# Selective state-space layer with low-rank adapters and gated experts

A Trainium2 kernel in raw Bass, and a series of changes to it. Each change is traced through the code, then its result is given.

The kernel walks eight groups of 256 tokens, and in each group eight channel blocks of four units, with all five engines stepping through the same slots. In each slot the tensor engine fills PSUM banks `dBx`, `yp` and `jb`, the vector engine scans the states into `h`, the pool engine multiplies them by `Cb`, and the scalar engine computes step sizes, decays and PSUM copies. Small jobs listed in `JOBS`, `FIRST`, `SIXTH` and `FINAL` are placed in the slots and handle projections, adapters, gating and the expert output of the same and neighbouring groups. Most jobs signal `full[name]` when their matmuls end and `taken[name]` when their result has been read out, and `tenant` keeps, for each job bank, the waits that release its last user. The output goes through the two halves of `obuf`, whose stores by the sync engine are counted in `out_done`.

## The inputs

The reference program's inputs, by name, type and shape:

~~~text
x: float32 [32, 64, 1024]
itok_B_0_15: int32 [32]
itok_B_6_15: int32 [32]
L0_cond_W: float32 [1024, 1024]
L0_cond_lora_A: float32 [16, 1024, 16]
L0_cond_lora_B: float32 [16, 16, 1024]
L0_attn_A_log: float32 [1024, 16]
L0_attn_D: float32 [1024]
L0_attn_x_proj_w: float32 [64, 1024]
L0_attn_dt_proj_w: float32 [1024, 32]
L0_attn_dt_proj_b: float32 [1024]
L0_cond2_base_weight: float32 [1024, 1024]
L0_cond2_base_bias: float32 [1024]
L0_cond2_lora_A_w: float32 [32, 16, 1024]
L0_cond2_lora_B_w: float32 [32, 1024, 16]
L0_ffn_router_w: float32 [4, 1024]
L0_ffn_A: float32 [4, 16, 1024]
L0_ffn_B: float32 [4, 1024, 16]
~~~

## The kernel

This version passes the check below. Parts that the changes do not touch are left out, as marked.

~~~python
import concourse.bass as bass
from concourse import mybir
from contextlib import ExitStack
P = 128
BATCHES, STEPS, D = 32, 64, 1024
R = 16
GROUPS = 8
GB_ = BATCHES // GROUPS
T = GB_ * STEPS
TT = T // P
K = D // P
DTR = 32
E = 4
EM = E * R
HS = R // 2
UNIT = HS * P
UNITS = 4
LAG = 3
Q = 32
NQ = T // Q
ROWS = 3 * Q
NDA, NH, NHC, NDT = 2, 2, 4, 4
PARTS = ((0, 0), (0, 1), (1, 0))
LORA2_SCALE = 16.0 / 16.0 ** 0.5
OF_PREVIOUS = {"x1T", "FB", "A2T", "mid", "h2T", "mid2", "rank", "gate", "gm", "out"}
NXRES = 3
OF_NEXT = {"cond", "xproj", "Bst"}
OF_AFTER_NEXT = {"xT", "GAs", "xr"}
def job(name, i, bank, ks=None, ahead=None):
    if ahead is None:
        ahead = -1 if name in OF_PREVIOUS else 1 if name in OF_NEXT else 2 if name in OF_AFTER_NEXT else 0
    return name, i, bank, ks, ahead
JOBS = {
# ... lines 34 to 66 left out
FIRST = {
# ... lines 68 to 97 left out
    (7, 2): [job("cond", 0, "A", (4, 8), 2), job("stack", 9, "Y")],
    (7, 3): [job("cond", 1, "A", (0, 1), 2)],
}
SIXTH = {at: [q for q in JOBS[at] if q[4] < 2] for at in JOBS}
FINAL = {at: [q for q in JOBS[at] if q[4] < 1 and not (q[0] == "dtz" and q[1] >= K // 2) and not (q[0] == "stack" and q[1] >= K)]
         for at in JOBS}
for _at, _q in (((4, 1), job("x1T", 0, "A", ahead=0)), ((4, 3), job("A2T", 0, "A", ahead=0)), ((5, 1), job("FB", 0, "A", ahead=0)),
                ((5, 2), job("x1T", 1, "A", ahead=0)), ((7, 0), job("x1T", 2, "B", ahead=0)), ((7, 0), job("mid", 0, "A", (0, 2), 0)),
                ((7, 1), job("mid", 0, "A", (2, 4), 0)), ((7, 2), job("mid", 0, "A", (4, 6), 0))):
    FINAL[_at].append(_q)
LATE_ON_ACT = {"Bst", "FB", "GAs", "cond", "dtz", "h2T", "mid2", "out", "stack", "x1T", "xT", "xproj"}
LATE_ON_DVE = {"A2T", "FB", "GAs", "cond", "dtz", "gate", "h2T", "rank"}
DTX = {(0, 0): 2, (0, 1): 3, (1, 3): 4, (2, 1): 5, (3, 3): 6, (4, 2): 7, (6, 3): 8, (7, 0): 9}
DU = {(0, 1): 2, (1, 3): 3, (2, 3): 4, (3, 1): 5, (4, 0): 6, (5, 0): 7, (6, 3): 8, (7, 1): 9}
BANK_OF_B = next(q[2] for at in JOBS for q in JOBS[at] if q[0] == "Bst")
LORA_A, LORA2, LORA_B, LORA2_B = range(4)
ADAPTERS = {(1, 2): LORA2_B, (3, 0): 0, (4, 0): 1, (5, 2): 2}
DIAGONALS = {(0, 1): 3, (7, 0): 0, (7, 1): 1, (7, 3): 2}
def layer_kernel(nc, x, ids1, ids2, W, loraA, loraB, A_log, Dw, xproj_w, dtproj_w, dtproj_b,
                 W2, bias2, lora2A, lora2B, router_w, expA, expB, out):
    fp32, fr, i32 = mybir.dt.float32, mybir.dt.float32r, mybir.dt.int32
    ALU, ACT, AX = mybir.AluOpType, mybir.ActivationFunctionType, mybir.AxisListType
    DynSlice = bass.DynSlice
    ctx = ExitStack()
    with ctx:
        def sb(name, shape, dt=fp32):
            return ctx.enter_context(nc.sbuf_tensor(name, shape, dt))
        def sem(name):
            return ctx.enter_context(nc.semaphore(name))
        ident = sb("ident", [P, P])
        diag = sb("diag", [P, Q])
        own_batch = sb("own_batch", [P, GB_])
        own_rank = sb("own_rank", [P, TT, GB_ * R])
        before = sb("before", [P, E, E])
        idx = sb("idx", [1, 2, BATCHES], i32)
        negA = sb("negA", [P, K, R])
        Dsb = sb("Dsb", [P, K])
        xprojT = sb("xprojT", [P, K, 2 * DTR])
        dtprojT = sb("dtprojT", [3 * DTR + 2, D], fr)
        FT = sb("FT", [P, K, EM + E])
        G2 = sb("G2", [P, K, EM + E + GB_ * R])
        cF = sb("cF", [P, EM + E])
        bias_sb = sb("bias_sb", [P, K])
        xin = sb("xin", [P, 2, D // 2])
        Wst = sb("Wst", [P, 2, 2, K, P], fr)
        xT = sb("xT", [P, 2, K, T], fr)
        GA = sb("GA", [P, GB_, K, R])
        GAs = sb("GAs", [P, K, 2, GB_ * R], fr)
        GB = sb("GB", [P, D])
# ... lines 147 to 150 left out
        FB = sb("FB", [P, EM + E])
# ... lines 152 to 154 left out
        dtin = sb("dtin", [3 * DTR + 2, T], fr)
        Bhl = sb("Bhl", [P, NQ, R], fr)
        Bd = sb("Bd", [P, NQ, R, Q], fr)
        Cb = sb("Cb", [P, UNITS, UNIT])
        x1 = sb("x1", [P, 2, TT, D])
        x1T = sb("x1T", [P, K, T])
        h2m = sb("h2m", [P, TT, GB_ * R])
        gmT = h2m
        obuf = sb("obuf", [P, 2, D // 2])
        beats = sb("beats", [P, 2, TT * E * E])
        gate = sb("gate", [P, 6, TT * E])
        dt = sb("dt", [P, NDT, T])
        dtx = sb("dtx", [P, T])
        Du = sb("Du", [P, 4, T])
        HL = sb("HL", [P, 2, 2, P], fr)
# ... lines 170 to 176 left out
        def xin_of(G, i):
            if G < 2 and i >= 2:
                return x1[:, 1, i - 2, 0:D // 2]
            return xin[:, i % 2, :]
        def xT_of(part, i):
            return xT[:, part, K // 2 * (i // 2):K // 2 * (i // 2 + 1), P * (i % 2):P * (i % 2 + 1)]
# ... lines 183 to 194 left out
        HELD_BY = {5: 0, 6: 1, 7: 2}
# ... lines 196 to 201 left out
        def B3_of(g):
            return hC[DTR:DTR + R, 0, 0:3 * T] if g == 0 else x1T[DTR:DTR + R, 0:3, :].rearrange("p k t -> p (k t)")
        dBx = [ctx.enter_context(nc.psum_tensor(f"dBx{i}", [P, UNIT], fp32)) for i in range(2)]
        yp = [ctx.enter_context(nc.psum_tensor(f"yp{i}", [P, 512], fp32)) for i in range(2)]
        jb = [ctx.enter_context(nc.psum_tensor(f"jb{i}", [P, 512], fp32)) for i in range(2)]
        W_scratch = nc.dram_tensor("W_scratch", [K, P, 2 * K * P], fp32, kind="Internal").ap()
        dtx_scratch = nc.dram_tensor("dtx_scratch", [GROUPS * K, P, 2 * 2 * P], fp32, kind="Internal").ap()
        c_scratch = nc.dram_tensor("c_scratch", [GROUPS, UNITS, UNIT], fp32, kind="Internal").ap()
# ... lines 210 to 239 left out
        def wait(eng, s, value):
            if value > 0:
                eng.wait_ge(s, value)
        def wait_alone(eng, passed, *waits):
            for s, v in zip(waits[::2], waits[1::2]):
                wait(eng, s, v)
                eng.sem_inc(passed, 1)
        def nth(name, G, i):
            return per_group.get(name, 1) * G + i + 1
        def jobs_of(G, par, j, un):
            table = {0: FIRST, GROUPS - 2: SIXTH, GROUPS - 1: FINAL}.get(G, JOBS)
            for name, i, bank, ks, ahead in table[j, un]:
                yield name, i, G + ahead, (par + ahead) % 2, yp[j % 2] if bank == "Y" else None if bank is None else jb["AB".index(bank)], bank, ks
        def ended_at(G, par, j, un):
            for name, i, g, gpar, psum, bank, ks in jobs_of(G, par, j, un):
                if ks is None or ks[1] == K:
                    yield name, i, g, gpar, psum
# ... lines 257 to 264 left out
        def groups(eng, body):
            for g in range(GROUPS):
                body(g, g % 2)
        x_tok = x.rearrange("b s d -> (b s) d").rearrange("(g tt p) d -> g p tt d", tt=TT, p=P)
        out_tok = out.rearrange("b s d -> (b s) d").rearrange("(g tt p) d -> g p tt d", tt=TT, p=P)
        def of_group(ap, G):
            return ap[G]
        def every_eighth(rows, i):
            return rows.rearrange("m (p k) -> m k p", k=K)[:, 4 * i:4 * i + 4, :]
        def set_bank(i):
            return dBx[i % 4 // 2][:, 512 * (i % 2):512 * (i % 2 + 1)]
        def times_C(un):
            return (hC[:, un % NHC, :].rearrange("p (n b t) -> p b n t", n=HS, b=2),
                    h[:, un % NH, :].rearrange("p (b n t) -> p b n t", n=HS, b=2),
                    Cb[:, un, :].rearrange("p (b n t) -> p b n t", n=HS, b=2))
        def W_chunk(o):
            return Wst[:, o % 2, :, :, :].bitcast(fp32).rearrange("p h k o -> p (h k o)")
# ... lines 282 to 288 left out
        def load_W_raw(eng, quarter):
            c = slice(256 * quarter, 256 * (quarter + 1))
            for a in range(2):
                eng.dma_start(Wraw[a][:, :, c], W.rearrange("(a p k) o -> a p k o", p=P, a=2)[a][:, :, c]).then_inc(s_W[quarter], 16)
        def load_x(eng, G, i):
            if G:
                eng.wait_ge(full["xT"], i + 1 if G == 1 else 4 * G + i - 1)
            eng.dma_start(xin_of(G, i), of_group(x_tok, G)[:, i % 2, D // 2 * (i // 2):D // 2 * (i // 2 + 1)]).then_inc(xin_in[i], 16)
        @block.sync
        def _(sp_e):
# ... lines 299 to 308 left out
            def load_lora_a(G):
                wait_alone(sp_e, sp_passed, full["xr"], G)
                wait(sp_e, b2_put, G - 1)
                load_adapters(G, 0, loraA, lambda b: GA[:, b, :, :].rearrange("p (h k) r -> p h (k r)", h=2), ga_in)
            def load_lora_b(G):
                wait_alone(sp_e, sp_passed, full["cond"], K * G)
                for half in range(2):
                    load_adapters(G, 0, loraB, lambda b: GB[64 * half + R * b:64 * half + R * (b + 1), :], gb_in, again=True)
            def load_lora2(G):
                wait_alone(sp_e, sp_passed, full["A2T"], G)
                load_adapters(G, 1, lora2A, lambda b: GA2[R * b:R * (b + 1), :], a2_in, again=True)
            def load_lora2_b(G):
                wait_alone(sp_e, sp_passed, GA_split, min(G + 2, GROUPS))
                load_adapters(G, 1, lora2B, lambda b: GA[:, b, :, :].rearrange("p k r -> p (k r)"), b2_in)
            def load_xres(G, j, t):
                wait(sp_e, x1_made, t - NXRES + 1)
                sp_e.dma_start(xres[:, t % NXRES, :, :], of_group(x_tok, G)[:, :, P * j:P * (j + 1)])\
                    .then_inc(xres_in[t % NXRES], 16)
# ... lines 327 to 335 left out
            def spread_c(G, un):
                if un == 0:
                    wait(sp_e, cscr_out, 64 * G + 64)
                wait(sp_e, hC_made, UNITS * K * G - UNITS + un + 1)
                src = c_scratch[G]
                sp_e.dma_start(Cb[:, un, :], src[un:un + 1, :].to_broadcast([P, UNIT])).then_inc(C_in[un], 16)
            def put_dtx(G, i):
                t = K * G + i
                wait_alone(sp_e, sp_passed, taken["stack"], t + 1)
                sp_e.dma_start(dtx_scratch[t], HL[:, :, :, :].bitcast(fp32).rearrange("p h a d -> p (h a d)")).then_inc(HL_out, 16)
# ... lines 346 to 352 left out
            def store(G, i):
                wait_alone(sp_e, sp_passed, taken["out"], 4 * G + i + 1)
                half, tt = i // 2, i % 2
                sp_e.dma_start(of_group(out_tok, G)[:, tt, half * 512:(half + 1) * 512], obuf[:, i % 2, :])\
                    .then_inc(out_done[i % 2], 16)
# ... lines 358 to 423 left out
                        if j == K - 1 and un >= 1 and not last:
                            spread_c(G + 1, un - 1)
            groups(sp_e, body)
            for i in range(4):
                store(GROUPS - 1, i)
            for s in out_done:
                sp_e.wait_ge(s, 16 * (2 * GROUPS + 1))
            sp_e.wait_ge(cscr_out, 64 * GROUPS)
            for s in W_in:
                sp_e.wait_ge(s, 16 * (K // 2 * (GROUPS - 1)))
        @block.gpsimd
        def _(pool):
            made = 0
            def step(ins):
                nonlocal made
                made += 1
                ins.then_inc(s_cst, 1)
                pool.wait_ge(s_cst, made)
            def select(view, pattern, base, cm, op=ALU.not_equal, fill=1.0):
                step(pool.affine_select(out=view, in_=view, compare_op=op, fill=fill, base=base,
                                        pattern=pattern, channel_multiplier=cm))
            step(pool.memset(ident[:, :], 0.0))
            select(ident[:, :], [[-1, P]], 0, 1)
            step(pool.memset(own_batch[:, :], 1.0))
            for half in range(2):
                v = own_batch[64 * half:64 * (half + 1), :]
                select(v, [[-R, GB_]], 0, 1, ALU.is_ge, 0.0)
                select(v, [[R, GB_]], R - 1, -1, ALU.is_ge, 0.0)
            step(pool.memset(own_rank[:, :, :], 0.0))
            for b in range(GB_):
                step(pool.memset(own_rank[STEPS * (b % 2):STEPS * (b % 2 + 1), b // 2, R * b:R * (b + 1)], 1.0))
            step(pool.memset(diag[:, :], 0.0))
            for b in range(3):
                select(diag[Q * b:Q * (b + 1), :], [[-1, Q]], 0, 1)
            step(pool.memset(before[:, :, :], 1.0))
            select(before[:, :, :], [[1, E], [-1, E]], 0, 0, ALU.is_gt, 0.0)
            step(pool.memset(dtin[3 * DTR:, :].bitcast(fp32), 1.0))
            def make_dtx(G, i):
                if i >= K:
                    pool.wait_ge(taken["cond"], K // 2 * (G + 2))
                pool.wait_ge(taken["dtz"], K // 2 * G + i // 2 + 1)
                wait(pool, full["stack"], K * G + i)
                pool.tensor_tensor(dtx[:, :], dt[:, i % NDT, :], u[:, i % K, :], ALU.mult).then_inc(dtx_made, 1)
            pool.wait_ge(s_expB, 64)
            pool.tensor_copy(expB_n.rearrange("p k (e r) -> p k e r", e=E), expB_rows.rearrange("p e k r -> p k e r")).then_inc(expB_put, 1)
            pool.wait_ge(taken["cond"], K // 2)
            for i in range(2):
                make_dtx(0, i)
            def body(G, par):
                first, final = (G == g for g in (0, GROUPS - 1))
                for j in range(K):
                    for un in range(UNITS):
                        s = UNITS * (K * G + j) + un
                        pool.wait_ge(h_made, s + 1)
                        wait(pool, sum_done, s - NHC + 1)
                        if j == 0:
                            pool.wait_ge(C_in[un], 16 * G + 16)
                            if first and un:
                                pool.wait_ge(gt_full, K - 3 + un)
                        ns = slice(0, HS // 2 if s + 1 == UNITS * K * GROUPS else HS)
                        pool.tensor_tensor(*(x[:, :, ns, :] for x in times_C(un)), ALU.mult).then_inc(hC_made, 1)
                        if (j, un) in DTX and not (final and DTX[j, un] >= K):
                            make_dtx(G, DTX[j, un])
            groups(pool, body)
        @block.scalar
        def _(act):
            def softplus_parts(q, k, psum):
                act.wait_ge(full["dtz"], q + 1)
                wait(act, dtx_made, 2 * q - 2)
                wait(act, taken["dtz"], q - 1)
                wait(act, dA_made, R * (2 * q - 2))
                b = dt[:, 2 * k % NDT:2 * k % NDT + 2, :].rearrange("p i t -> p (i t)")
                act.activation(b, psum[:, :], ACT.Abs).then_inc(sp_step, 1)
                act.wait_ge(sp_step, 3 * q + 1)
                act.activation(b, b, ACT.Exp, scale=-1.0).then_inc(sp_step, 1)
                act.wait_ge(sp_step, 3 * q + 2)
                act.activation(b, b, ACT.Ln, bias=1.0).then_inc(sp_step, 1)
            def make_Du(G, i):
                t = K * G + i
                act.wait_ge(taken["cond"], K // 2 * G + i // 2 + 1)
                wait(act, sum_done, UNITS * (t - 3))
                act.activation(Du[:, i % 4, :], u[:, i % K, :], ACT.Copy, scale=Dsb[:, i % K:i % K + 1]).then_inc(Du_made, 1)
            def decays(G, j, half, part):
                q = 2 * (K * G + j) + half
                if part == 0:
                    act.wait_ge(taken["dtz"], K // 2 * G + j // 2 + 1)
                    wait(act, h_made, 2 * (q - NDA) + 2)
                for n in range(4 * part, 4 * part + 4):
                    act.activation(
                        dA[:, half % NDA, :].rearrange("p (b n t) -> p b n t", b=GB_, n=HS)[:, :, n, 1:STEPS],
                        dt[:, j % NDT, :].rearrange("p (b t) -> p b t", b=GB_)[:, :, 1:STEPS],
                        ACT.Exp, scale=negA[:, j, HS * half + n:HS * half + n + 1]).then_inc(dA_made, 1)
            def job(name, i, g, psum):
                if name == "dtz":
                    return softplus_parts(K // 2 * g + i, i, psum)
                if name in ("xr", "mid", "rank", "gate", "out"):
                    return
                if name == "GAs":
                    act.wait_ge(ga_in, 64 * g + 64)
                    wait(act, full["xr"], g)
                    act.activation(GAs[:, :, 0, :].rearrange("p k (b r) -> p k b r", b=GB_), GA[:, :, :, :].rearrange("p b k r -> p k b r"), ACT.Copy).then_inc(GAh_made, 1)
                    return
                if name == "mid2":
                    act.wait_ge(gate_step, GATE_STEPS * g + 2)
                    act.activation(gate[:, 1, :], gate[:, 0, :], ACT.Exp).then_inc(gate_exp, 1)
                    return
                if name == "cond" and i % 2 == 0:
                    return
                act.wait_ge(full[name], nth(name, g, i))
                if name == "stack":
                    wait(act, HL_out, 16 * (K * g + i))
                    act.activation(HL[:, 0, :, :].rearrange("p q d -> p (q d)"), psum[:, 0:2 * P], ACT.Copy).then_inc(hi_made, 1)
                elif name == "x1T":
                    act.activation(x1T[:, 2 * i:2 * i + 2, :].rearrange("p k t -> p (k t)"), psum[:, :], ACT.Copy).then_inc(taken[name], 1)
                elif name == "xT":
                    act.activation(xT_of(0, i), psum[:, :].rearrange("p (k t) -> p k t", k=K // 2), ACT.Copy)\
                        .then_inc(xh_made, 1)
                elif name == "cond":
                    wait(act, dtx_made, K * (g - 1) + i + 1)
                    wait(act, Du_made, K * (g - 1) + i + 1)
                    act.activation(u[:, i - 1:i + 1, :].rearrange("p k t -> p (k t)"), psum[:, :], ACT.Copy).then_inc(taken[name], 1)
                elif name == "xproj":
                    wait(act, cscr_out, 64 * g)
                    act.activation(dtin[0:DTR, :], psum[0:DTR, 0:T], ACT.Copy).then_inc(dtin_hi, 1)
                    act.wait_ge(dtin_hi, g + 1)
                    act.activation(dtin[DTR:2 * DTR, :], dtin[0:DTR, :].bitcast(fp32), ACT.Copy).then_inc(bc_made, 1)
                    act.activation(B3_of(g).rearrange("p (q h t) -> p q h t", q=NQ, h=3),
                                   psum[DTR:DTR + R, 0:T].rearrange("p (q t) -> p q t", q=NQ).unsqueeze(2).to_broadcast([R, NQ, 3, Q]),
                                   ACT.Copy).then_inc(bc_made, 1)
                    act.activation(BC[DTR:2 * DTR, :], psum[DTR:2 * DTR, 0:T], ACT.Copy).then_inc(bc_made, 1)
                elif name == "Bst":
                    wait(act, b_step, 2 * g)
                    act.activation(Bhl[2 * Q:ROWS, :, :].rearrange("p q n -> p (q n)"), psum[2 * Q:ROWS, 0:NQ * R], ACT.Copy).then_inc(b_step, 1)
                elif name == "A2T":
                    act.activation(G2[:, :, EM + E:], psum[:, :].rearrange("p (k m) -> p k m", k=K), ACT.Copy).then_inc(taken[name], 1)
                elif name == "FB":
                    act.activation(FB[64:P, :], psum[64:P, 0:EM + E], ACT.Copy).then_inc(taken[name], 1)
                elif name == "cF":
                    act.activation(cF[:, :], psum[:, 0:EM + E], ACT.Copy).then_inc(taken[name], 1)
                elif name == "h2T":
                    act.activation(low2, psum[0:64, 0:T], ACT.Copy).then_inc(taken[name], 1)
                elif name == "gm":
                    wait(act, full["out"], 4 * g)
                    act.activation(gm[0:EM, 0, :], psum[0:EM, 0:T], ACT.Copy).then_inc(gm_hi, 1)
                    act.activation(gm[EM:P, 0, :], psum[0:EM, 0:T], ACT.Copy).then_inc(gm_hi, 1)
            act.add_instruction(mybir.InstLoadActFuncSet(name=nc.get_next_instruction_name(), act_func_set_id=LN_EXP_TABLES))
            load_W_raw(act, 0)
            act.dma_start(xproj_n, xproj_w).then_inc(s_setw, 16)
            act.dma_start(dtproj_n, dtproj_w.rearrange("(p k) r -> p k r", k=K)).then_inc(s_setw, 16)
            load_W_raw(act, 1)
            def W_high(o):
                if o in HELD_BY:
                    act.wait_ge(full["cond"], HELD_BY[o] + 1)
                    act.wait_ge(W_out[HELD_BY[o]], 16)
                act.wait_ge(s_W[o // 2], 32)
                for a in range(2):
                    last = act.activation(first_W[o][:, 0, K // 2 * a:K // 2 * (a + 1), :], Wraw[a][:, :, P * o:P * (o + 1)], ACT.Copy)
                last.then_inc(Wh_made, 1)
            def put_W(o):
                act.wait_ge(Wl_made, o + 1)
                act.dma_start(W_scratch[o], first_W[o].bitcast(fp32).rearrange("p h k o -> p (h k o)")).then_inc(W_out[o], 16)
            for i in range(4):
                job("xT", i, 0, jb[(i + 1) % 2])
            load_W_raw(act, 2)
            W_high(0)
            W_high(1)
            load_W_raw(act, 3)
            act.wait_ge(set_full, 1)
            act.activation(xprojT[:, :, :].rearrange("p k m -> p (k m)"), dBx[0][:, 0:512], ACT.Copy).then_inc(set_taken, 1)
            for i in range(2):
                act.wait_ge(set_full, 2 + i)
                act.activation(every_eighth(dtprojT[0:DTR, :], i), set_bank(1 + i)[0:DTR, :].rearrange("m (k p) -> m k p", p=P), ACT.Copy)\
                    .then_inc(w_hi, 1)
                act.wait_ge(w_hi, 2 * i + 1)
                act.activation(every_eighth(dtprojT[2 * DTR:3 * DTR, :], i), every_eighth(dtprojT[0:DTR, :], i).bitcast(fp32), ACT.Copy)\
# ... lines 599 to 606 left out
            for o in range(1, K):
                if o == 1:
                    act.wait_ge(full["cond"], 2)
                    act.activation(u[:, 0, :], jb[0][:, 0:T], ACT.Copy)
                    act.activation(u[:, 1, :], jb[1][:, T:2 * T], ACT.Copy).then_inc(taken["cond"], 1)
                else:
                    job("cond", o, 0, jb[o // 2 % 2])
# ... lines 614 to 616 left out
                if o == 1:
                    act.wait_ge(s_b, 16)
                    act.activation(b_part[0], b_raw, ACT.Copy).then_inc(b_split, 1)
                if o == 1:
                    for i in range(2):
                        act.wait_ge(set_full, 4 + i)
                        act.activation(FT[:, 4 * i:4 * i + 4, :].rearrange("p k m -> p (k m)"), set_bank(3 + i)[:, 0:4 * (EM + E)], ACT.Copy)\
                            .then_inc(set_taken, 1)
                if o == 5:
                    for i in range(4):
# ... lines 627 to 650 left out
            def body(G, par):
                last = G == GROUPS - 1
                for j in range(K):
                    for un in range(UNITS):
                        if (j, un) == (2, 2):
                            act.wait_ge(b2_in, 64 * G + 64)
                            wait(act, full["FB"], G)
                            act.activation(B2g[:, :, :].rearrange("p k (b r) -> p k b r", b=GB_), GA[:, :, :, :].rearrange("p b k r -> p k b r"),
                                           ACT.Copy).then_inc(b2_put, 1)
                        if G == 0 and (j, un) == (0, 2):
                            act.wait_ge(gt_full, K)
                            for i in range(2):
                                act.activation(G2[:, 4 * i:4 * i + 4, 0:EM + E], yp[i][:, 0:4 * (EM + E)].rearrange("p (t m) -> p t m", t=4),
                                               ACT.Copy).then_inc(gt_taken, 1)
                        for name, i, g, gpar, psum in ended_before(G, par, j, un):
                            if name in LATE_ON_ACT:
# ... lines 667 to 683 left out
                            make_Du(G, DU[j, un])
            groups(act, body)
            job("x1T", 3, GROUPS - 1, jb[1])
            job("h2T", 0, GROUPS - 1, jb[1])
            job("mid2", 0, GROUPS - 1, jb[0])
            job("gm", 0, GROUPS - 1, jb[1])
        @block.vector
        def _(dve):
            def step_size(q, k, psum):
                dve.wait_ge(sp_step, 3 * q + 3)
                b = dt[:, 2 * k % NDT:2 * k % NDT + 2, :].rearrange("p i t -> p (i t)")
                dve.scalar_tensor_tensor(b, psum[:, :], 0.0, b, ALU.max, ALU.add).then_inc(taken["dtz"], 1)
            def add_residual(G, par, j, t):
                dve.wait_ge(sum_done, UNITS * (t + 1))
                dve.wait_ge(xres_in[t % NXRES], 16 * (t // NXRES + 1))
                dve.tensor_tensor(x1[:, par, :, P * j:P * (j + 1)], yp[j % 2][:, 0:T].rearrange("p (tt d) -> p tt d", tt=TT),
                                  xres[:, t % NXRES, :, :], ALU.add).then_inc(x1_made, 1)
            def b_diagonals(G, un):
                dve.wait_ge(b_step, 2 * G + 2)
# ... lines 703 to 705 left out
                dve.tensor_tensor(
                    Bd[0:ROWS, NQ // 2 * p:NQ // 2 * (p + 1), HS * half:HS * (half + 1), :],
                    rows[:, NQ // 2 * p:NQ // 2 * (p + 1), HS * half:HS * (half + 1)].unsqueeze(3).to_broadcast(of),
                    diag[0:ROWS, :].unsqueeze(1).unsqueeze(1).to_broadcast(of), ALU.mult).then_inc(Bd_made, 1)
            def te(i):
                return gate[:, i, :].rearrange("p (a e) -> p a e", a=TT)
            def ee(i):
                return beats[:, i, :].rearrange("p (a e f) -> p a e f", a=TT, e=E)
            def gating(g, piece, psum):
                n = (0, 3, 6, 8, 11)[piece]
                def link(ins):
                    nonlocal n
                    n += 1
                    ins.then_inc(gate_step, 1)
                def linked():
                    dve.wait_ge(gate_step, GATE_STEPS * g + n)
# ... lines 722 to 752 left out
                    link(dve.reciprocal(gate[:, 2, 0:TT], gate[:, 3, 0:TT]))
                else:
                    link(dve.scalar_tensor_tensor(te(4), by_expert, LORA2_SCALE,
                                                  gate[:, 2, 0:TT].unsqueeze(2).to_broadcast(shape), ALU.mult, ALU.mult))
                    linked()
                    of = [P, TT, E, R]
                    dve.tensor_tensor(gmT[:, :, :].rearrange("p a (e r) -> p a e r", e=E),
                                      mids[:, :, 0:EM].rearrange("p a (e r) -> p a e r", e=E),
                                      te(4).unsqueeze(3).to_broadcast(of), ALU.mult).then_inc(gated, 1)
                assert n == (3, 6, 8, 11, 12)[piece]
            def job(name, i, g, gpar, psum):
                if name in ("rank", "gate"):
                    return gating(g, i + (1 if name == "rank" else 3), jb[1] if psum is None else psum)
                if name == "GAs":
                    dve.wait_ge(GAh_made, g + 1)
                    dve.tensor_tensor(GAs[:, :, 1, :].rearrange("p k (b r) -> p k b r", b=GB_), GA[:, :, :, :].rearrange("p b k r -> p k b r"),
                                      GAs[:, :, 0, :].bitcast(fp32).rearrange("p k (b r) -> p k b r", b=GB_), ALU.subtract).then_inc(GA_split, 1)
                    return
                if name == "dtz":
                    return step_size(K // 2 * g + i, i, psum)
                if name == "stack":
                    dve.wait_ge(hi_made, K * g + i + 1)
                    dve.tensor_tensor(HL[:, 1, :, :].rearrange("p q d -> p (q d)"), psum[:, 0:2 * P],
                                      HL[:, 0, :, :].bitcast(fp32).rearrange("p q d -> p (q d)"), ALU.subtract).then_inc(taken[name], 1)
                elif name == "xT":
                    dve.wait_ge(xh_made, 4 * g + i + 1)
                    dve.tensor_tensor(xT_of(1, i), psum[:, :].rearrange("p (k t) -> p k t", k=K // 2), xT_of(0, i).bitcast(fp32), ALU.subtract)\
                        .then_inc(taken[name], 1)
                elif name == "xr":
                    dve.wait_ge(full[name], g + 1)
                    dve.tensor_tensor(low[:, :].rearrange("p (b t) -> p b t", b=GB_), psum[:, 0:T].rearrange("p (b t) -> p b t", b=GB_),
                                      own_batch[:, :].unsqueeze(2).to_broadcast([P, GB_, STEPS]), ALU.mult).then_inc(taken[name], 1)
                elif name == "xproj":
                    dve.wait_ge(dtin_hi, g + 1)
                    dve.tensor_tensor(dtin[2 * DTR:3 * DTR, :], psum[0:DTR, 0:T], dtin[0:DTR, :].bitcast(fp32), ALU.subtract)\
                        .then_inc(dtin_lo, 1)
                elif name == "Bst":
                    dve.wait_ge(b_step, 2 * g + 1)
                    low_rows = psum[2 * Q:ROWS, 0:NQ * R]
                    dve.tensor_tensor(low_rows, low_rows, Bhl[2 * Q:ROWS, :, :].rearrange("p q n -> p (q n)").bitcast(fp32), ALU.subtract)\
                        .then_inc(b_step, 1)
                elif name == "mid":
                    dve.wait_ge(h2_raw, g + 1)
                    dve.tensor_tensor(h2m[:, :, :], psum[:, 0:TT * G2W].rearrange("p (a c) -> p a c", a=TT)[:, :, EM + E:],
                                      own_rank[:, :, :], ALU.mult).then_inc(h2_masked, 1)
                elif name == "mid2":
                    dve.wait_ge(full["mid"], g + 1)
                    gating(g, 0, psum)
                elif name == "gm":
                    dve.wait_ge(gm_hi, 2 * g + 2)
                    dve.tensor_tensor(gm[0:EM, 1, :], psum[0:EM, 0:T], gm[0:EM, 0, :].bitcast(fp32), ALU.subtract).then_inc(taken[name], 1)
                elif name == "out":
                    dve.wait_ge(full[name], 4 * g + i + 1)
                    dve.wait_ge(out_done[i % 2], 16 * (2 * g + i // 2 + 1))
                    half, tt = i // 2, i % 2
                    dve.tensor_tensor(obuf[:, i % 2, :], psum[:, :], x1[:, gpar, tt, half * 512:(half + 1) * 512], ALU.add)\
                        .then_inc(taken[name], 1)
            dve.wait_ge(s_cst, CONSTS)
            for s in out_done:
                dve.sem_inc(s, 16)
            def W_low(o):
                dve.wait_ge(Wh_made, o + 1)
                for a in range(2):
                    last = dve.tensor_tensor(first_W[o][:, 1, K // 2 * a:K // 2 * (a + 1), :], Wraw[a][:, :, P * o:P * (o + 1)],
                                             first_W[o][:, 0, K // 2 * a:K // 2 * (a + 1), :].bitcast(fp32), ALU.subtract)
                last.then_inc(Wl_made, 1)
# ... lines 819 to 834 left out
            for o in range(5, K):
                W_low(o)
                if o == K - 1:
                    for i in range(2):
                        dve.wait_ge(expB_hi, i + 1)
                        dve.tensor_tensor(every_eighth(expBT[EM:P, :], i), set_bank(5 + i)[0:EM, :].rearrange("m (k p) -> m k p", p=P),
                                          every_eighth(expBT[0:EM, :], i).bitcast(fp32), ALU.subtract)\
                            .then_inc(set_taken, 1)
            dve.wait_ge(Wl_made, K)
            for i in range(NDA):
# ... lines 845 to 859 left out
            def body(G, par):
                first, final = (G == g for g in (0, GROUPS - 1))
                for j in range(K):
                    t = K * G + j
                    for un in range(UNITS):
# ... lines 865 to 869 left out
                        dve.wait_ge(dBx_full, s + 1)
                        dve.wait_ge(dA_made, R * t + HS * (half + 1))
                        wait(dve, hC_made, s - NH + 1)
                        dve.tensor_tensor_scan(h[:, un % NH, :], dA[:, half % NDA, UNIT * p:UNIT * (p + 1)], dBx[un % 2][:, :],
                                               0.0, ALU.mult, ALU.add).then_inc(h_made, 1)
                        if j == K - 1 and (j, un) in DIAGONALS and not final:
                            b_diagonals(G + 1, DIAGONALS[j, un])
# ... lines 877 to 885 left out
            G = GROUPS - 1
# ... lines 887 to 892 left out
            job("mid2", 0, G, G % 2, jb[0])
            for i in range(2):
                job("rank", i, G, G % 2, jb[0])
            for i in range(2):
                job("gate", i, G, G % 2, jb[0])
            job("gm", 0, G, G % 2, jb[1])
            for i in range(4):
                job("out", i, G, G % 2, jb[i % 2])
        @block.tensor
        def _(pe):
            tenant = {}
            def mm(o, lhsT, rhs, start, stop, **kw):
                return pe.matmul(o, lhsT, rhs, start=start, stop=stop, **kw)
            def tr(o, in_, n, first=0):
                return pe.matmul(o, in_, ident[first:first + n, first:first + n], is_transpose=True, start=True, stop=True)
            def released(name, i, g):
# ... lines 909 to 917 left out
            def job(name, i, g, gpar, psum, bank, ks=(0, K)):
# ... lines 919 to 922 left out
                ks = ks or (0, K)
                if name == "mid2":
                    pe.wait_ge(taken["h2T"], g + 1)
                    pe.wait_ge(taken["FB"], g + 1)
                    early = g == GROUPS - 1
                    for tt in range(TT):
                        last = mm(psum[:, G2W * tt:G2W * tt + EM + E], low2[:, P * tt:P * (tt + 1)], FB[64:P, :],
                                  False, early, skip_group_check=True)
                    for tt in range(0 if early else TT):
                        last = mm(psum[:, G2W * tt:G2W * tt + EM + E], ident[:, :], cF[:, :], False, True, skip_group_check=True)
                    last.then_inc(full["mid"], 1)
                    tenant[bank] = released(name, i, g)
                    return
# ... lines 936 to 939 left out
                elif bank in tenant:
                    for s, v in zip(tenant[bank][::2], tenant[bank][1::2]):
                        wait(pe, s, v)
                tenant[bank] = released(name, i, g)
                if name == "dtz":
                    of = g if i < K // 2 else g + 1
                    pe.wait_ge(bc_made, 3 * of + 1)
                    pe.wait_ge(dtin_lo, of + 1)
                    for a in range(2):
                        k = (2 * i + a) % K
# ... lines 950 to 974 left out
                elif name == "cond":
# ... lines 976 to 985 left out
                    if i == 0:
                        pe.wait_ge(taken["xr"], g + 1)
                        pe.wait_ge(gb_in, 128 * g + 128)
                    last = mm(psum[:, at:at + T], GB[:, P * i:P * (i + 1)], low[:, :], False, True)
                elif name == "xproj":
                    pe.wait_ge(taken["cond"], K // 2 * g + ks[1] // 2)
                    for k in range(*ks):
                        last = mm(psum[0:2 * DTR, 0:T], xprojT[:, k, :], u[:, k, :], k == 0, k == K - 1)
                    if ks[1] < K:
                        return
                elif name == "Bst":
                    for q in range(NQ):
                        last = pe.matmul(psum[0:ROWS, R * q:R * (q + 1)], B3_of(g)[:, ROWS * q:ROWS * (q + 1)],
                                         ident[DTR:DTR + R, DTR:DTR + R], is_transpose=True, start=True, stop=True)
# ... lines 1000 to 1006 left out
                elif name == "mid":
                    if ks[0] == 0:
                        pe.wait_ge(taken["A2T"], g + 1)
                    pe.wait_ge(taken["x1T"], K // 2 * g + (ks[1] + 1) // 2)
                    for k in range(*ks):
                        for tt in range(TT):
# ... lines 1013 to 1018 left out
                    return
                elif name == "cF":
                    for k in range(K):
                        last = mm(psum[:, 0:EM + E], bias_sb[:, k:k + 1].to_broadcast([P, P]), FT[:, k, :], k == 0, k == K - 1)
                elif name == "h2T":
                    for tt in range(TT):
                        last = tr(psum[0:64, P * tt:P * (tt + 1)], h2m[:, tt, :], P)
                elif name == "gm":
                    for tt in range(TT):
                        last = tr(psum[0:EM, P * tt:P * (tt + 1)], gmT[:, tt, :], P)
                elif name == "out":
                    pe.wait_ge(taken["gm"], g + 1)
                    half, tt = i // 2, i % 2
                    of = slice(half * 512, (half + 1) * 512)
                    mm(psum[:, :], gm[:, 0, P * tt:P * (tt + 1)], expBT[:, of], True, False)
                    last = mm(psum[:, :], gm[0:EM, 1, P * tt:P * (tt + 1)], expBT[0:EM, of], False, True)
                last.then_inc(full[name], 1)
            def b_times_dtx(G, j, un):
                t = K * G + j
                s, half, p = UNITS * t + un, un // 2, un % 2
                if t == 0 and un == 1:
                    wait_alone(pe, pe_passed, taken["dtz"], 2)
                if un == 0:
                    wait_alone(pe, pe_passed, stacked_in[j % 2], 48 * (t // 2 + 1))
                if j == 0:
                    wait_alone(pe, pe_passed, Bd_made, UNITS * G + un + 1)
                wait_alone(pe, pe_passed, h_made, s - 1)
                for a in range(NQ // 2):
                    q = NQ // 2 * p + a
                    o = dBx[un % 2][:, :].rearrange("p (b n q t) -> p b q n t", b=2, n=HS, q=2)[:, a // 2, a % 2, :, :]
                    last = mm(o, stacked[0:ROWS, j % 2, a, p, :], Bd[0:ROWS, q, HS * half:HS * (half + 1), :], True, True)
                last.then_inc(dBx_full, 1)
            def sum_states(G, j, un):
# ... lines 1052 to 1054 left out
                if un == 0:
                    for s, v in zip(tenant["Y"][::2], tenant["Y"][1::2]):
                        wait(pe, s, v)
                y = yp[j % 2][:, P * p:P * (p + 1)]
                for n in range(HS):
# ... lines 1060 to 1079 left out
            def times_W2(k):
                pe.wait_ge(s_W2[k], 16)
                for t in range(K):
                    last = mm(yp[t // 4][:, n * (t % 4):n * (t % 4 + 1)], W2c[k][:, P * t:P * (t + 1)], FT[:, k, :],
                              k == 0 and t % 4 == 0, k == K - 1, skip_group_check=True)
                last.then_inc(gt_full, 1)
# ... lines 1086 to 1123 left out
            for k in (4, 5):
                times_W2(k)
            pe.wait_ge(set_taken, 5)
            def body(G, par):
                first = G == 0
# ... lines 1129 to 1142 left out
            G = GROUPS - 1
# ... lines 1144 to 1148 left out
                                      ("gm", 0, "B", None), ("out", 0, "A", None), ("out", 1, "B", None), ("out", 2, "A", None),
                                      ("out", 3, "B", None)):
                job(name, i, G, G % 2, jb["AB".index(bank)], bank, ks)
LN_EXP_TABLES = 6
GATE_STEPS = 12
G2W = EM + E + GB_ * R
CONSTS = 19
_INS = ['x', 'itok_B_0_15', 'itok_B_6_15', 'L0_cond_W', 'L0_cond_lora_A', 'L0_cond_lora_B', 'L0_attn_A_log', 'L0_attn_D',
        'L0_attn_x_proj_w', 'L0_attn_dt_proj_w', 'L0_attn_dt_proj_b', 'L0_cond2_base_weight', 'L0_cond2_base_bias',
        'L0_cond2_lora_A_w', 'L0_cond2_lora_B_w', 'L0_ffn_router_w', 'L0_ffn_A', 'L0_ffn_B']
def kernel(**inputs):
    import numpy as _np
    import concourse.bacc as _bacc
# ... lines 1162 to 1165 left out
    for name in _INS:
        a = _np.ascontiguousarray(inputs[name])
        arrays[f"in_{name}"] = a
        args.append(nc.dram_tensor(f"in_{name}", a.shape, _mybir.dt.from_np(a.dtype), kind="ExternalInput").ap())
    o = nc.dram_tensor("out_0", (BATCHES, STEPS, D), _mybir.dt.float32, kind="ExternalOutput").ap()
# ... lines 1171 to 1174 left out
~~~

## The check

Each version is built for the chip and then run in the instruction-level simulator with its race detector on. The run must end, and the outputs must be finite and agree with the reference within bounds. A version can fail by a data race (a PSUM bank conflict among them), a semaphore race, a deadlock, NaN or inf, wrong values, a read of memory that it has not written, or a refusal by the build. The simulator fills memory that was never written with NaN and refuses most reads of bytes that still belong to an earlier tile.

## Change 1, to the kernel above

~~~diff
--- before.py
+++ after.py
@@ -101,7 +101,7 @@
 SIXTH = {at: [q for q in JOBS[at] if q[4] < 2] for at in JOBS}
 FINAL = {at: [q for q in JOBS[at] if q[4] < 1 and not (q[0] == "dtz" and q[1] >= K // 2) and not (q[0] == "stack" and q[1] >= K)]
          for at in JOBS}
-for _at, _q in (((4, 1), job("x1T", 0, "A", ahead=0)), ((4, 3), job("A2T", 0, "A", ahead=0)), ((5, 1), job("FB", 0, "A", ahead=0)),
+for _at, _q in (((5, 0), job("x1T", 0, "A", ahead=0)), ((4, 3), job("A2T", 0, "A", ahead=0)), ((5, 1), job("FB", 0, "A", ahead=0)),
                 ((5, 2), job("x1T", 1, "A", ahead=0)), ((7, 0), job("x1T", 2, "B", ahead=0)), ((7, 0), job("mid", 0, "A", (0, 2), 0)),
                 ((7, 1), job("mid", 0, "A", (2, 4), 0)), ((7, 2), job("mid", 0, "A", (4, 6), 0))):
     FINAL[_at].append(_q)
@@ -427,7 +427,7 @@
             for i in range(4):
                 store(GROUPS - 1, i)
             for s in out_done:
-                sp_e.wait_ge(s, 16 * (2 * GROUPS + 1))
+                sp_e.wait_ge(s, 16 * (2 * GROUPS))
             sp_e.wait_ge(cscr_out, 64 * GROUPS)
             for s in W_in:
                 sp_e.wait_ge(s, 16 * (K // 2 * (GROUPS - 1)))
@@ -516,7 +516,7 @@
             def job(name, i, g, psum):
                 if name == "dtz":
                     return softplus_parts(K // 2 * g + i, i, psum)
-                if name in ("xr", "mid", "rank", "gate", "out"):
+                if name in ("xr", "mid", "rank", "gate"):
                     return
                 if name == "GAs":
                     act.wait_ge(ga_in, 64 * g + 64)
@@ -566,6 +566,9 @@
                     wait(act, full["out"], 4 * g)
                     act.activation(gm[0:EM, 0, :], psum[0:EM, 0:T], ACT.Copy).then_inc(gm_hi, 1)
                     act.activation(gm[EM:P, 0, :], psum[0:EM, 0:T], ACT.Copy).then_inc(gm_hi, 1)
+                elif name == "out":
+                    wait(act, out_done[i % 2], 16 * (2 * g + i // 2))
+                    act.activation(obuf[:, i % 2, :], psum[:, :], ACT.Copy).then_inc(taken[name], 1)
             act.add_instruction(mybir.InstLoadActFuncSet(name=nc.get_next_instruction_name(), act_func_set_id=LN_EXP_TABLES))
             load_W_raw(act, 0)
             act.dma_start(xproj_n, xproj_w).then_inc(s_setw, 16)
@@ -687,6 +690,8 @@
             job("h2T", 0, GROUPS - 1, jb[1])
             job("mid2", 0, GROUPS - 1, jb[0])
             job("gm", 0, GROUPS - 1, jb[1])
+            for i in range(4):
+                job("out", i, GROUPS - 1, jb[i % 2])
         @block.vector
         def _(dve):
             def step_size(q, k, psum):
@@ -896,8 +901,6 @@
             for i in range(2):
                 job("gate", i, G, G % 2, jb[0])
             job("gm", 0, G, G % 2, jb[1])
-            for i in range(4):
-                job("out", i, G, G % 2, jb[i % 2])
         @block.tensor
         def _(pe):
             tenant = {}
@@ -1030,8 +1033,11 @@
                     pe.wait_ge(taken["gm"], g + 1)
                     half, tt = i // 2, i % 2
                     of = slice(half * 512, (half + 1) * 512)
-                    mm(psum[:, :], gm[:, 0, P * tt:P * (tt + 1)], expBT[:, of], True, False)
-                    last = mm(psum[:, :], gm[0:EM, 1, P * tt:P * (tt + 1)], expBT[0:EM, of], False, True)
+                    for a in range(K // 2):
+                        pe.matmul(psum[:, P * a:P * (a + 1)], x1T[:, K // 2 * half + a, P * tt:P * (tt + 1)], ident[:, :],
+                                  is_transpose=True, start=a == 0, stop=False, skip_group_check=True)
+                    mm(psum[:, :], gm[:, 0, P * tt:P * (tt + 1)], expBT[:, of], False, False, skip_group_check=True)
+                    last = mm(psum[:, :], gm[0:EM, 1, P * tt:P * (tt + 1)], expBT[0:EM, of], False, True, skip_group_check=True)
                 last.then_inc(full[name], 1)
             def b_times_dtx(G, j, un):
                 t = K * G + j
~~~

The change seeds each `out` product in PSUM with transposes of `x1T`, copies `psum` to `obuf` on the scalar engine, drops the vector engine's closing `out` loop, lowers the final `out_done` wait, and moves an `x1T` job in `FINAL`. Two things are to be checked: whether each `obuf` tile and each `taken["out"]` count has exactly one producer, and whether every `out_done` threshold matches the increments made.

`store(G, i)` waits for `taken["out"]` at `4 * G + i + 1`, up to 32. In the kernel the scalar `job` returns at once for `out`, so the counts come from the vector engine's `elif name == "out":` branch: 4 from its closing loop and 28 from its `body`, for groups 0 to 6. The diff drops the loop and keeps the branch. The scalar `job` gains a branch of its own, and `LATE_ON_ACT` lists `out`.

For `out` 0 of group 0 both engines wait for `full["out"]` at 1. The scalar threshold on `out_done[0]` is 0; the vector threshold is 16, which `dve.sem_inc(s, 16)` alone supplies. Nothing orders the two, so both read the same PSUM bank over all partitions and both write `obuf[:, 0, :]`. The Trainium skill's PSUM page counts even two reads as a bank collision.

Each `out_done` ends at 16 + 16 * 16 = 272. The closing wait for 256, and the scalar wait for 16 before `out` 2 of group 0, are each one store short. Both apply later than `out` 0, where the bank is already contended.

Verdict: it fails with a data race.

Result: the version failed with a data race.

~~~text
PsumBankConflict: PSUM bank conflict (core 0): DVE READ(jb1) and the earlier Activation READ(jb1) both use PSUM bank 7, partitions 0-31, and nothing orders them: the earlier instruction is Activation instruction #388 and engine DVE is only synchronized with Activation instructions through #383. Two engines may not access one 2048-byte PSUM bank within the same 32-partition quadrant at the same time, reads included and whether or not their bytes overlap (here partitions 0-127 on Activation and 0-127 on DVE): the bank is one single-ported RAM per partition and the hardware does not arbitrate. On trn2 the NEFF runs to completion and NRT reports TRAINIUM_NC_ERROR_TYPE_PSUM_COLLISION (NRT_EXEC_COMPLETED_WITH_ERR, code 1004), a colliding read can return corrupted data and a colliding Activation or DVE write is mostly dropped; measured for every pairing of a PE write, an Activation read or write and a DVE read or write in one block, clean across quadrants and across banks. Order the two with a semaphore wait, or put them on different banks. (neuron-cc's scheduler fences such pairs, in a pass concourse does not run; Tile serializes the accesses to each PSUM bank.)
[cut]
~~~

## Change 2, to the kernel above

This one passes the check and is taken as given; a later change starts from it.

~~~diff
--- before.py
+++ after.py
@@ -101,7 +101,7 @@
 SIXTH = {at: [q for q in JOBS[at] if q[4] < 2] for at in JOBS}
 FINAL = {at: [q for q in JOBS[at] if q[4] < 1 and not (q[0] == "dtz" and q[1] >= K // 2) and not (q[0] == "stack" and q[1] >= K)]
          for at in JOBS}
-for _at, _q in (((4, 1), job("x1T", 0, "A", ahead=0)), ((4, 3), job("A2T", 0, "A", ahead=0)), ((5, 1), job("FB", 0, "A", ahead=0)),
+for _at, _q in (((5, 0), job("x1T", 0, "A", ahead=0)), ((4, 3), job("A2T", 0, "A", ahead=0)), ((5, 1), job("FB", 0, "A", ahead=0)),
                 ((5, 2), job("x1T", 1, "A", ahead=0)), ((7, 0), job("x1T", 2, "B", ahead=0)), ((7, 0), job("mid", 0, "A", (0, 2), 0)),
                 ((7, 1), job("mid", 0, "A", (2, 4), 0)), ((7, 2), job("mid", 0, "A", (4, 6), 0))):
     FINAL[_at].append(_q)
@@ -427,7 +427,7 @@
             for i in range(4):
                 store(GROUPS - 1, i)
             for s in out_done:
-                sp_e.wait_ge(s, 16 * (2 * GROUPS + 1))
+                sp_e.wait_ge(s, 16 * (2 * GROUPS))
             sp_e.wait_ge(cscr_out, 64 * GROUPS)
             for s in W_in:
                 sp_e.wait_ge(s, 16 * (K // 2 * (GROUPS - 1)))
@@ -516,7 +516,7 @@
             def job(name, i, g, psum):
                 if name == "dtz":
                     return softplus_parts(K // 2 * g + i, i, psum)
-                if name in ("xr", "mid", "rank", "gate", "out"):
+                if name in ("xr", "mid", "rank", "gate"):
                     return
                 if name == "GAs":
                     act.wait_ge(ga_in, 64 * g + 64)
@@ -566,6 +566,9 @@
                     wait(act, full["out"], 4 * g)
                     act.activation(gm[0:EM, 0, :], psum[0:EM, 0:T], ACT.Copy).then_inc(gm_hi, 1)
                     act.activation(gm[EM:P, 0, :], psum[0:EM, 0:T], ACT.Copy).then_inc(gm_hi, 1)
+                elif name == "out":
+                    wait(act, out_done[i % 2], 16 * (2 * g + i // 2))
+                    act.activation(obuf[:, i % 2, :], psum[:, :], ACT.Copy).then_inc(taken[name], 1)
             act.add_instruction(mybir.InstLoadActFuncSet(name=nc.get_next_instruction_name(), act_func_set_id=LN_EXP_TABLES))
             load_W_raw(act, 0)
             act.dma_start(xproj_n, xproj_w).then_inc(s_setw, 16)
@@ -687,6 +690,8 @@
             job("h2T", 0, GROUPS - 1, jb[1])
             job("mid2", 0, GROUPS - 1, jb[0])
             job("gm", 0, GROUPS - 1, jb[1])
+            for i in range(4):
+                job("out", i, GROUPS - 1, jb[i % 2])
         @block.vector
         def _(dve):
             def step_size(q, k, psum):
@@ -801,15 +806,7 @@
                 elif name == "gm":
                     dve.wait_ge(gm_hi, 2 * g + 2)
                     dve.tensor_tensor(gm[0:EM, 1, :], psum[0:EM, 0:T], gm[0:EM, 0, :].bitcast(fp32), ALU.subtract).then_inc(taken[name], 1)
-                elif name == "out":
-                    dve.wait_ge(full[name], 4 * g + i + 1)
-                    dve.wait_ge(out_done[i % 2], 16 * (2 * g + i // 2 + 1))
-                    half, tt = i // 2, i % 2
-                    dve.tensor_tensor(obuf[:, i % 2, :], psum[:, :], x1[:, gpar, tt, half * 512:(half + 1) * 512], ALU.add)\
-                        .then_inc(taken[name], 1)
             dve.wait_ge(s_cst, CONSTS)
-            for s in out_done:
-                dve.sem_inc(s, 16)
             def W_low(o):
                 dve.wait_ge(Wh_made, o + 1)
                 for a in range(2):
@@ -896,8 +893,6 @@
             for i in range(2):
                 job("gate", i, G, G % 2, jb[0])
             job("gm", 0, G, G % 2, jb[1])
-            for i in range(4):
-                job("out", i, G, G % 2, jb[i % 2])
         @block.tensor
         def _(pe):
             tenant = {}
@@ -1030,8 +1025,11 @@
                     pe.wait_ge(taken["gm"], g + 1)
                     half, tt = i // 2, i % 2
                     of = slice(half * 512, (half + 1) * 512)
-                    mm(psum[:, :], gm[:, 0, P * tt:P * (tt + 1)], expBT[:, of], True, False)
-                    last = mm(psum[:, :], gm[0:EM, 1, P * tt:P * (tt + 1)], expBT[0:EM, of], False, True)
+                    for a in range(K // 2):
+                        pe.matmul(psum[:, P * a:P * (a + 1)], x1T[:, K // 2 * half + a, P * tt:P * (tt + 1)], ident[:, :],
+                                  is_transpose=True, start=a == 0, stop=False, skip_group_check=True)
+                    mm(psum[:, :], gm[:, 0, P * tt:P * (tt + 1)], expBT[:, of], False, False, skip_group_check=True)
+                    last = mm(psum[:, :], gm[0:EM, 1, P * tt:P * (tt + 1)], expBT[0:EM, of], False, True, skip_group_check=True)
                 last.then_inc(full[name], 1)
             def b_times_dtx(G, j, un):
                 t = K * G + j
~~~

## Change 3, to the kernel above

This one passes the check and is taken as given; a later change starts from it.

~~~diff
--- before.py
+++ after.py
@@ -589,7 +589,7 @@
             W_high(1)
             load_W_raw(act, 3)
             act.wait_ge(set_full, 1)
-            act.activation(xprojT[:, :, :].rearrange("p k m -> p (k m)"), dBx[0][:, 0:512], ACT.Copy).then_inc(set_taken, 1)
+            act.activation(xprojT[:, 0:K, :].rearrange("p k m -> p (k m)"), dBx[0][:, 0:512], ACT.Copy).then_inc(set_taken, 1)
             for i in range(2):
                 act.wait_ge(set_full, 2 + i)
                 act.activation(every_eighth(dtprojT[0:DTR, :], i), set_bank(1 + i)[0:DTR, :].rearrange("m (k p) -> m k p", p=P), ACT.Copy)\
~~~

## Change 4, on top of change 3

This one passes the check and is taken as given; a later change starts from it.

~~~diff
--- before.py
+++ after.py
@@ -132,7 +132,7 @@
         idx = sb("idx", [1, 2, BATCHES], i32)
         negA = sb("negA", [P, K, R])
         Dsb = sb("Dsb", [P, K])
-        xprojT = sb("xprojT", [P, K, 2 * DTR])
+        xprojT = sb("xprojT", [P, K + 1, 2 * DTR])
         dtprojT = sb("dtprojT", [3 * DTR + 2, D], fr)
         FT = sb("FT", [P, K, EM + E])
         G2 = sb("G2", [P, K, EM + E + GB_ * R])
@@ -158,7 +158,7 @@
         Cb = sb("Cb", [P, UNITS, UNIT])
         x1 = sb("x1", [P, 2, TT, D])
         x1T = sb("x1T", [P, K, T])
-        h2m = sb("h2m", [P, TT, GB_ * R])
+        h2m = sb("h2m", [P, TT + 1, GB_ * R])
         gmT = h2m
         obuf = sb("obuf", [P, 2, D // 2])
         beats = sb("beats", [P, 2, TT * E * E])
@@ -458,6 +458,8 @@
             step(pool.memset(before[:, :, :], 1.0))
             select(before[:, :, :], [[1, E], [-1, E]], 0, 0, ALU.is_gt, 0.0)
             step(pool.memset(dtin[3 * DTR:, :].bitcast(fp32), 1.0))
+            for rest in (xprojT[:, K, :], h2m[:, TT, :], low2_rows[0:64, :], FB[0:64, :], gm[EM:P, 1, :].bitcast(fp32)):
+                step(pool.memset(rest, 0.0))
             def make_dtx(G, i):
                 if i >= K:
                     pool.wait_ge(taken["cond"], K // 2 * (G + 2))
@@ -756,7 +758,7 @@
                                                   gate[:, 2, 0:TT].unsqueeze(2).to_broadcast(shape), ALU.mult, ALU.mult))
                     linked()
                     of = [P, TT, E, R]
-                    dve.tensor_tensor(gmT[:, :, :].rearrange("p a (e r) -> p a e r", e=E),
+                    dve.tensor_tensor(gmT[:, 0:TT, :].rearrange("p a (e r) -> p a e r", e=E),
                                       mids[:, :, 0:EM].rearrange("p a (e r) -> p a e r", e=E),
                                       te(4).unsqueeze(3).to_broadcast(of), ALU.mult).then_inc(gated, 1)
                 assert n == (3, 6, 8, 11, 12)[piece]
@@ -793,7 +795,7 @@
                         .then_inc(b_step, 1)
                 elif name == "mid":
                     dve.wait_ge(h2_raw, g + 1)
-                    dve.tensor_tensor(h2m[:, :, :], psum[:, 0:TT * G2W].rearrange("p (a c) -> p a c", a=TT)[:, :, EM + E:],
+                    dve.tensor_tensor(h2m[:, 0:TT, :], psum[:, 0:TT * G2W].rearrange("p (a c) -> p a c", a=TT)[:, :, EM + E:],
                                       own_rank[:, :, :], ALU.mult).then_inc(h2_masked, 1)
                 elif name == "mid2":
                     dve.wait_ge(full["mid"], g + 1)
@@ -926,7 +928,7 @@
                     pe.wait_ge(taken["FB"], g + 1)
                     early = g == GROUPS - 1
                     for tt in range(TT):
-                        last = mm(psum[:, G2W * tt:G2W * tt + EM + E], low2[:, P * tt:P * (tt + 1)], FB[64:P, :],
+                        last = mm(psum[:, G2W * tt:G2W * tt + EM + E], low2_rows[:, P * tt:P * (tt + 1)], FB[:, :],
                                   False, early, skip_group_check=True)
                     for tt in range(0 if early else TT):
                         last = mm(psum[:, G2W * tt:G2W * tt + EM + E], ident[:, :], cF[:, :], False, True, skip_group_check=True)
@@ -990,7 +992,7 @@
                 elif name == "xproj":
                     pe.wait_ge(taken["cond"], K // 2 * g + ks[1] // 2)
                     for k in range(*ks):
-                        last = mm(psum[0:2 * DTR, 0:T], xprojT[:, k, :], u[:, k, :], k == 0, k == K - 1)
+                        last = mm(psum[:, 0:T], xprojT[:, k:k + 2, :].rearrange("p a m -> p (a m)"), u[:, k, :], k == 0, k == K - 1)
                     if ks[1] < K:
                         return
                 elif name == "Bst":
@@ -1022,10 +1024,10 @@
                         last = mm(psum[:, 0:EM + E], bias_sb[:, k:k + 1].to_broadcast([P, P]), FT[:, k, :], k == 0, k == K - 1)
                 elif name == "h2T":
                     for tt in range(TT):
-                        last = tr(psum[0:64, P * tt:P * (tt + 1)], h2m[:, tt, :], P)
+                        last = tr(psum[:, P * tt:P * (tt + 1)], h2m[:, tt:tt + 2, :].rearrange("p a m -> p (a m)"), P)
                 elif name == "gm":
                     for tt in range(TT):
-                        last = tr(psum[0:EM, P * tt:P * (tt + 1)], gmT[:, tt, :], P)
+                        last = tr(psum[:, P * tt:P * (tt + 1)], gmT[:, tt:tt + 2, :].rearrange("p a m -> p (a m)"), P)
                 elif name == "out":
                     pe.wait_ge(taken["gm"], g + 1)
                     half, tt = i // 2, i % 2
~~~

## Change 5, on top of change 4

~~~diff
--- before.py
+++ after.py
@@ -1024,16 +1024,16 @@
                         last = mm(psum[:, 0:EM + E], bias_sb[:, k:k + 1].to_broadcast([P, P]), FT[:, k, :], k == 0, k == K - 1)
                 elif name == "h2T":
                     for tt in range(TT):
-                        last = tr(psum[:, P * tt:P * (tt + 1)], h2m[:, tt:tt + 2, :].rearrange("p a m -> p (a m)"), P)
+                        last = tr(psum[0:64, P * tt:P * (tt + 1)], h2m[:, tt, :], P)
                 elif name == "gm":
                     for tt in range(TT):
-                        last = tr(psum[:, P * tt:P * (tt + 1)], gmT[:, tt:tt + 2, :].rearrange("p a m -> p (a m)"), P)
+                        last = tr(psum[0:EM, P * tt:P * (tt + 1)], gmT[:, tt, :], P)
                 elif name == "out":
                     pe.wait_ge(taken["gm"], g + 1)
                     half, tt = i // 2, i % 2
                     of = slice(half * 512, (half + 1) * 512)
                     mm(psum[:, :], gm[:, 0, P * tt:P * (tt + 1)], expBT[:, of], True, False)
-                    last = mm(psum[:, :], gm[0:EM, 1, P * tt:P * (tt + 1)], expBT[0:EM, of], False, True)
+                    last = mm(psum[:, :], gm[:, 1, P * tt:P * (tt + 1)], expBT[:, of], False, True)
                 last.then_inc(full[name], 1)
             def b_times_dtx(G, j, un):
                 t = K * G + j
@@ -1154,7 +1154,7 @@
 LN_EXP_TABLES = 6
 GATE_STEPS = 12
 G2W = EM + E + GB_ * R
-CONSTS = 19
+CONSTS = 24
 _INS = ['x', 'itok_B_0_15', 'itok_B_6_15', 'L0_cond_W', 'L0_cond_lora_A', 'L0_cond_lora_B', 'L0_attn_A_log', 'L0_attn_D',
         'L0_attn_x_proj_w', 'L0_attn_dt_proj_w', 'L0_attn_dt_proj_b', 'L0_cond2_base_weight', 'L0_cond2_base_bias',
         'L0_cond2_lora_A_w', 'L0_cond2_lora_B_w', 'L0_ffn_router_w', 'L0_ffn_A', 'L0_ffn_B']
~~~

The change returns the `h2T` and `gm` transposes to 64 columns, widens the second `out` matmul to all rows of `gm[:, 1]` and `expBT`, and sets `CONSTS` to 24. Two things are to be checked: whether `CONSTS` equals the number of `s_cst` increments made by `step`, and whether `gm[EM:P, 1, :]` holds zeros whenever an `out` matmul reads it.

Before the `for rest in` loop, `step` runs 2 times for `ident`, 5 for `own_batch`, 5 for `own_rank`, 4 for `diag`, 2 for `before` and once for `dtin`, 19 in all. The loop adds five memsets, which makes 24. Each `step` adds 1 to `s_cst` and waits for its own count, and all 24 come ahead of `pool.wait_ge(s_expB, 64)`. So `dve.wait_ge(s_cst, CONSTS)` asks for a value that is reached, and it passes only when the last memset, on `gm[EM:P, 1, :]`, is done.

The scalar `gm` branch writes `gm[0:EM, 0, :]` and `gm[EM:P, 0, :]`, and the vector one writes `gm[0:EM, 1, :]`. Rows 64 to 127 of plane 1 lie outside all three, and apart from the memset no other printed line writes `gm`. An `out` job waits for `taken["gm"]`, which the vector engine raises after its `s_cst` wait, so the zeros are in place before the first read. They multiply rows of `expBT` that the first `out` matmul reads as well, and add nothing.

The 64-column transposes fill `psum[0:64]`, exactly the rows that the `h2T` and `gm` copies read.

Verdict: it passes the check.

Result: the version passed the check.

## Change 6, to the kernel above

~~~diff
--- before.py
+++ after.py
@@ -427,7 +427,7 @@
             for i in range(4):
                 store(GROUPS - 1, i)
             for s in out_done:
-                sp_e.wait_ge(s, 16 * (2 * GROUPS + 1))
+                sp_e.wait_ge(s, 16 * (2 * GROUPS))
             sp_e.wait_ge(cscr_out, 64 * GROUPS)
             for s in W_in:
                 sp_e.wait_ge(s, 16 * (K // 2 * (GROUPS - 1)))
~~~

The change lowers the sync engine's closing wait on each `out_done` semaphore from `16 * (2 * GROUPS + 1)` to `16 * (2 * GROUPS)`. Two things are to be checked: whether the new threshold, given the vector engine's `dve.sem_inc(s, 16)`, is reached only after the last `store` on each semaphore has landed, and whether no DMA reading `obuf` is still outstanding when the kernel ends.

Each `store(G, i)` adds 16 to `out_done[i % 2]`. Two stores per group on each semaphore over 8 groups give 256, and `dve.sem_inc(s, 16)` gives 16 more, so each ends at 272. The new threshold `16 * (2 * GROUPS)` is 256, the head start plus 15 stores. In group 7 the vector `out` branch for `i` = 2 itself waits for `out_done[0]` at 16 * (14 + 1 + 1) = 256 before it fills `obuf`, and `store(7, 2)` waits for `taken["out"]` at 31, which that add supplies. The value 256 therefore stands before the sixteenth store is issued, and `i` = 3 repeats this on `out_done[1]`. The threshold covers no part of the last store.

Those two stores read `obuf[:, 0, :]` and `obuf[:, 1, :]`. The waits that follow are on `cscr_out` and `W_in`. By the Trainium skill's DMA page only the full increment shows that a transfer's data landed; completion is not FIFO per issuing engine. The program can end with both steps from 256 to 272 outstanding, and the last output columns not yet written.

Verdict: it fails with a semaphore race.

Result: the version failed with a semaphore race.

~~~text
SemaphoreRace: The program ends on core 0 but no engine of the core is ordered after these semaphore increments. Wait for each on core 0 before the program ends (a plain Pool drain also waits for Pool's own DMAs):
  semaphore $155 out0_done: SP (I-2113) (incremented it to 272)
  semaphore $156 out1_done: SP (I-2116) (incremented it to 272)
~~~

## Change 7, on top of change 2

~~~diff
--- before.py
+++ after.py
@@ -1025,11 +1025,8 @@
                     pe.wait_ge(taken["gm"], g + 1)
                     half, tt = i // 2, i % 2
                     of = slice(half * 512, (half + 1) * 512)
-                    for a in range(K // 2):
-                        pe.matmul(psum[:, P * a:P * (a + 1)], x1T[:, K // 2 * half + a, P * tt:P * (tt + 1)], ident[:, :],
-                                  is_transpose=True, start=a == 0, stop=False, skip_group_check=True)
-                    mm(psum[:, :], gm[:, 0, P * tt:P * (tt + 1)], expBT[:, of], False, False, skip_group_check=True)
-                    last = mm(psum[:, :], gm[0:EM, 1, P * tt:P * (tt + 1)], expBT[0:EM, of], False, True, skip_group_check=True)
+                    mm(psum[:, :], gm[:, 0, P * tt:P * (tt + 1)], expBT[:, of], True, False)
+                    last = mm(psum[:, :], gm[0:EM, 1, P * tt:P * (tt + 1)], expBT[0:EM, of], False, True)
                 last.then_inc(full[name], 1)
             def b_times_dtx(G, j, un):
                 t = K * G + j
~~~

The change removes the `x1T` transposes from the `out` job and lets its two `gm` by `expBT` matmuls form the whole accumulation group, with `start` on the first. Two things are to be checked: whether `obuf` receives the residual held in `x1` as well as the expert product, and whether the group's `start` and `stop` flags leave only the intended terms in `psum`.

In the version it starts from, the scalar branch fills the tile with `act.activation(obuf[:, i % 2, :], psum[:, :], ACT.Copy)`, a plain copy, and `store` sends `obuf` to `out_tok`. The vector `job` there has no `out` branch, so the output is exactly what the tensor engine leaves in `psum`. The residual entered through four transposes per `out` job, of `x1T[:, K // 2 * half + a, P * tt:P * (tt + 1)]` against `ident`, one per 128 columns. The diff deletes them. The operands left are `gm` and `expBT`. The sum that `add_residual` puts into `x1` is thus no longer added to any output element.

The first matmul has `start` set. It clears the written bits of the whole 2 KiB bank and overwrites all 512 columns. The second has `start` False and adds the product of `gm[0:EM, 1, :]`, then `stop` closes the group. The flags are right for the expert product and leave no stale term.

The `full`, `taken` and `out_done` counts are the same as before the edit, so the kernel runs to its end. It stores the expert product alone, which gives wrong values.

Verdict: it gives wrong values.

Result: the version gave wrong values.

~~~text
output 0 (32, 64, 1024): relative error 9.730e-01 (under 2e-2 is asked for); farthest at (1, 28, 612): -0.18733467161655426 for -7.933320045471191
~~~
